# A change to a kernel

A Trainium2 kernel in Tile. Each change is traced through the code before it is run; then its result is given, and at the end why.

## The inputs

The reference program's inputs, by name, type and shape:

~~~text
x: float32 [2, 512, 64, 64]
L0_conv_W_q: float32 [512, 512]
L0_conv_b_q: float32 [512]
L0_conv_W_kv: float32 [512, 1024]
L0_conv_b_kv: float32 [1024]
L0_conv_temperature: float32 [8, 1, 1]
L0_conv_query_embedding: float32 [8, 1, 64]
L0_conv_learnable_tokens: float32 [8, 64, 9]
L0_conv_learnable_bias: float32 [8, 1, 9]
L0_conv_W_sr: float32 [512, 512]
L0_conv_b_sr: float32 [512]
L0_conv_ln_g: float32 [512]
L0_conv_ln_b: float32 [512]
L0_conv_W_proj: float32 [512, 512]
L0_conv_b_proj: float32 [512]
L1_conv_w_q: float32 [512, 512]
L1_conv_w_off1: float32 [64]
L1_conv_b_off1: float32 [64]
L1_conv_w_off2: float32 [2, 64]
L1_conv_w_kv: float32 [1024, 512]
L1_conv_w_out: float32 [512, 512]
L1_conv_b_out: float32 [512]
L2_conv_w1: float32 [32, 512]
L2_conv_b1: float32 [32]
L2_conv_w2: float32 [512, 32]
L2_conv_b2: float32 [512]
L3_conv_Wq: float32 [512, 512]
L3_conv_Wk: float32 [512, 512]
L3_conv_Wv: float32 [512, 512]
L3_conv_Wo: float32 [512, 512]
L3_conv_proj: float32 [256, 64]
~~~

## The kernel

This version passes the check below. Parts that the changes do not touch are left out, as marked.

~~~python
from contextlib import ExitStack
import concourse.bass as bass
import concourse.tile as tile
from concourse import mybir
from concourse._compat import with_exitstack
F32 = mybir.dt.float32
I32 = mybir.dt.int32
AF = mybir.ActivationFunctionType
ALU = mybir.AluOpType
AX = mybir.AxisListType
PSUM = bass.MemoryType.PSUM
P = 128
C = 512
KC = C // P
W = 64
N = W * W
TB = 512
NB = N // TB
NT = TB // P
# ... lines 20 to 30 stand in the diff
def bcast(ap, axis, n):
    a = ap.unsqueeze(axis)
    shape = list(a.shape)
    shape[axis] = n
    return a.to_broadcast(shape)
def in_turn(*gens):
    gens = list(gens)
    while gens:
        gens = [g for g in gens if next(g, gens) is not gens]
class General:
    risk = None
    def __init__(self, tc, cst, vec):
        self.tc, self.nc = tc, tc.nc
        self.cst, self.vec = cst, vec
        self.ident = cst[:, C_ID:C_ID + P]
        self.grp = cst[:, C_GRP:C_GRP + P]
        self.mean = cst[:, C_MEAN:C_MEAN + P]
        self.one = cst[:, C_ONE:C_ONE + P]
        self.e2 = cst[:, C_E2:C_E2 + 2]
        self.mhalf = cst[:, C_MH:C_MH + 16]
    def group_stats(self, X, sp, pp):
        nc = self.nc
        mv = sp.tile([P, KC, 2], F32, name="gn_mv")
        for kc in range(KC):
            st = sp.tile([P, NB, 6], F32, name="gn_st", bufs=2)
            for b in range(NB):
                nc.vector.bn_stats(st[:, b, :], X[:, kc, b * TB:(b + 1) * TB])
            nc.vector.bn_aggr(mv[:, kc, :], st.rearrange("p b s -> p (b s)"))
        ps = pp.tile([P, TB], F32, name="mm")
        nc.tensor.matmul(ps[:, :KC], self.grp, mv[:, :, 0], start=True, stop=True)
        nmean = sp.tile([P, KC], F32, name="gn_nmean")
        nc.scalar.mul(nmean, ps[:, :KC], -1.0)
        var = sp.tile([P, KC], F32, name="gn_var")
        nc.vector.tensor_tensor(var, mv[:, :, 0], nmean, ALU.add)
        nc.vector.tensor_tensor(var, var, var, ALU.mult)
        nc.vector.tensor_tensor(var, var, mv[:, :, 1], ALU.add)
        ps = pp.tile([P, TB], F32, name="mm")
        nc.tensor.matmul(ps[:, :KC], self.grp, var, start=True, stop=True)
        nc.vector.tensor_scalar(var, ps[:, :KC], 1e-5, None, ALU.add)
        rstd = sp.tile([P, KC], F32, name="gn_rstd")
        nc.gpsimd.tensor_tensor(rstd, var, self.mhalf[:, :KC], ALU.pow)
        return nmean, rstd, mv
    def scale_rows(self, w, rstd):
        for kc in range(KC):
            self.nc.vector.tensor_scalar(w[:, kc], w[:, kc], rstd[:, kc:kc + 1], None, ALU.mult)
    def shift_bias(self, dst, w, nmean, pp, add=None):
        nc = self.nc
        oc_n = dst.shape[1]
        ps = pp.tile([P, TB], F32, name="mm")
        for oc in range(oc_n):
            for kc in range(KC):
                nc.tensor.matmul(ps[:, oc:oc + 1], w[:, kc, oc * P:(oc + 1) * P],
                                 nmean[:, kc:kc + 1], start=(kc == 0), stop=(kc == KC - 1))
        if add is None:
            nc.vector.tensor_copy(dst, ps[:, :oc_n])
        else:
            nc.vector.tensor_tensor(dst, ps[:, :oc_n], add, ALU.add)
    def shift_row(self, dst, w, nmean, pp):
        nc = self.nc
        ps = pp.tile([P, TB], F32, name="mm")
        for kc in range(KC):
            nc.tensor.matmul(ps, nmean[:, kc:kc + 1].to_broadcast([P, P]), w[:, kc, :],
                             start=(kc == 0), stop=(kc == KC - 1))
        nc.vector.tensor_copy(dst, ps)
    def project(self, ps, w, X, blk):
        for kc in range(KC):
            self.nc.tensor.matmul(ps, w[:, kc, :], X[:, kc, blk * TB:(blk + 1) * TB],
                                  start=(kc == 0), stop=(kc == KC - 1))
    def head_norm(self, out, raw, sq, sp, pp):
        nc = self.nc
        n = raw.free_size() // P
        ps = pp.tile([P, TB], F32, name="mm")
        for t in range(n):
            nc.tensor.matmul(ps[:, 2 * t:2 * t + 2], sq[:, t * P:(t + 1) * P], self.e2,
                             start=True, stop=True)
        rn = sp.tile([P, 2 * NT], F32, name="hn_rn", bufs=2)
        nc.vector.tensor_scalar(rn[:, :2 * n], ps[:, :2 * n], 1e-24, None, ALU.max)
        nc.gpsimd.tensor_tensor(rn[:, :2 * n], rn[:, :2 * n], self.mhalf[:, :2 * n], ALU.pow)
        re = sp.tile([P, 2 * NT, HD], F32, name="hn_re", bufs=1)
        nc.vector.tensor_copy(re[:, :2 * n], bcast(rn[:, :2 * n], 2, HD))
        ps = pp.tile([P, TB], F32, name="mm")
        for t in range(n):
            nc.tensor.transpose(ps[:, t * P:(t + 1) * P],
                                re[:, 2 * t:2 * t + 2].rearrange("p h c -> p (h c)"), self.ident)
        src = ps[:, :n * P]
        if len(out.shape) == 3:
            src = src.rearrange("p (y x) -> p y x", x=W)
            raw = raw.rearrange("p (y x) -> p y x", x=W)
        nc.vector.tensor_tensor(out, raw, src, ALU.mult)
    def scores(self, pS, q, keys, h):
        lo = h * HD
        for t in range(NT):
            self.nc.tensor.matmul(pS[:, t, :], q[lo:lo + HD, t * P:(t + 1) * P],
                                  keys[lo:lo + HD, :], start=True, stop=True)
    def weighted(self, psO, prob, vals, h, sp, pp):
# ... lines 126 to 130 left out
            ps = pp.tile([P, TB], F32, name="mm")
# ... lines 132 to 141 left out
    def layer0(self, X, Y, sp_scale, tokT, d):
        tc, nc, vec = self.tc, self.nc, self.vec
        with tc.tile_pool(name="l0", bufs=1) as sp:
            xs = sp.tile([P, KC, NK], F32, name="xs")
            with tc.tile_pool(name="l0a", bufs=1) as wp, \
                    tc.tile_pool(name="l0p", bufs=4, space=PSUM) as pp:
                w = wp.tile([P, KC, C], F32, name="w_sr")
                nc.sync.dma_start(w, d["W_sr"].rearrange("(kc p) o -> p kc o", p=P))
                nmean, rstd, _ = self.group_stats(X, sp, pp)
                self.pooled_tokens(X, xs, w, nmean, rstd, wp, pp)
            with tc.tile_pool(name="l0b", bufs=2) as wp, \
                    tc.tile_pool(name="l0s", bufs=2, space=PSUM) as pps, \
                    tc.tile_pool(name="l0m", bufs=3, space=PSUM) as pp, \
                    tc.tile_pool(name="l0o", bufs=1, space=PSUM) as ppo:
# ... lines 156 to 165 left out
            with tc.tile_pool(name="l0c", bufs=1) as wp, \
                    tc.tile_pool(name="l0q", bufs=4, space=PSUM) as pp:
# ... lines 168 to 173 left out
                        ps = pp.tile([P, TB], F32, name="mm")
# ... lines 175 to 181 left out
    def pooled_tokens(self, X, xs, w, nmean, rstd, wp, pp):
        nc, vec = self.nc, self.vec
        self.scale_rows(w, rstd)
        bias = wp.tile([P, KC], F32, name="b_sr")
        self.shift_bias(bias, w, nmean, pp, vec[:, V_BSR:V_BSR + KC])
        for blk in range(NB):
            for oc in range(KC):
                ps = pp.tile([P, TB], F32, name="mm")
# ... lines 190 to 195 left out
                dst = xs[:, oc, blk * 32:(blk + 1) * 32]
# ... lines 197 to 199 left out
        ps = pp.tile([P, TB], F32, name="mm")
        for kc in range(KC):
# ... lines 202 to 204 left out
        sq = wp.tile([P, KC, NK], F32, name="ln_sq")
        nc.scalar.activation(sq, xs, AF.Square)
        ps = pp.tile([P, TB], F32, name="mm")
# ... lines 208 to 214 left out
        ps = pp.tile([P, TB], F32, name="mm")
# ... lines 216 to 219 left out
        for kc in range(KC):
            nc.vector.tensor_scalar(xs[:, kc], xs[:, kc], vec[:, V_LNG + kc:V_LNG + kc + 1],
                                    vec[:, V_LNB + kc:V_LNB + kc + 1], ALU.mult, ALU.add)
    def local_chunk(self, X, Y, cc, xs, nmean, rstd, sp_scale, tokT, taps, d, wp, pps, pp, ppo):
        nc, vec = self.nc, self.vec
        c0 = cc * P
        own, halo, made = {}, {}, {}
        def setup():
            w3 = wp.tile([P, 3, KC, P], F32, name="w3")
# ... lines 229 to 231 left out
            wk, wv = w3[:, 1], w3[:, 2]
            bk = vec[:, V_BK + cc:V_BK + cc + 1]
            ps = pp.tile([P, TB], F32, name="mm")
# ... lines 235 to 239 left out
            ksq = wp.tile([P, TB], F32, name="sq", bufs=1)
# ... lines 241 to 245 left out
            ps = pp.tile([P, TB], F32, name="mm")
# ... lines 247 to 250 left out
            nc.scalar.activation(vraw[:, :NK], ps[:, :NK], AF.Identity,
                                 bias=vec[:, V_BK + KC + cc:V_BK + KC + cc + 1])
            yield
            vp = wp.tile([P, 2, P], F32, name="vp")
            ps = pp.tile([P, TB], F32, name="mm")
# ... lines 256 to 264 left out
            ps = pp.tile([P, TB], F32, name="mm")
# ... lines 266 to 273 left out
        def projected(i, blk):
            ps = pp.tile([P, TB], F32, name="mm")
# ... lines 276 to 278 left out
            sq = wp.tile([P, TB], F32, name="sq", bufs=1)
            nc.scalar.activation(sq, ps, AF.Square, bias=own["b3"][:, i:i + 1])
            return raw, sq
        def keys(blk):
# ... lines 283 to 285 left out
            raw, sq = projected(1, blk)
            yield
            ps = pp.tile([P, TB], F32, name="mm")
# ... lines 289 to 304 left out
        def prepare(blk):
            if blk == 0:
                yield from setup()
                yield from keys(0)
            if blk + 1 < NB:
                yield from keys(blk + 1)
            kx = halo[blk][0]
            raw, sq = projected(0, blk)
            yield
            qn = wp.tile([P, TB], F32, name="qn", bufs=1)
            self.head_norm(qn, raw, sq, wp, pp)
            qs = wp.tile([P, TB], F32, name="qs")
            nc.vector.tensor_scalar(qs, qn, vec[:, V_QE + cc:V_QE + cc + 1],
                                    sp_scale[:, cc:cc + 1], ALU.add, ALU.mult)
            yield
            ps = pp.tile([P, TB], F32, name="mm")
            nc.tensor.matmul(ps[:18, :], tokT[:, cc, :], qn, start=True, stop=True)
            lt = wp.tile([18, TB], F32, name="lt")
            nc.scalar.activation(lt, ps[:18, :], AF.Identity,
                                 bias=vec[:18, V_LB + cc:V_LB + cc + 1])
            ps = pp.tile([P, TB], F32, name="mm")
            for k in range(9):
                dy, dx = divmod(k, 3)
                pr = wp.tile([P, TB], F32, name="prod", bufs=3)
                nc.vector.tensor_tensor(
                    pr.rearrange("p (y x) -> p y x", x=W),
                    qs.rearrange("p (y x) -> p y x", x=W),
                    kx[:, dy:dy + 8, dx:dx + W], ALU.mult)
                nc.tensor.matmul(ps[:18, :], self.cst[:, C_TAP + 8 - k:C_TAP + 26 - k], pr,
                                 start=(k == 0), stop=(k == 8))
                if k % 3 == 2:
                    yield
            loc = wp.tile([18, TB], F32, name="loc", tag="prod", bufs=3)
            nc.scalar.copy(loc, ps[:18, :])
            ps = pp.tile([P, TB], F32, name="mm")
            for t in range(NT):
                nc.tensor.transpose(ps[:, t * 18:(t + 1) * 18], loc[:, t * P:(t + 1) * P],
                                    self.ident[:18, :18])
            locT = wp.tile([P, NT, 18], F32, name="locT")
            nc.scalar.copy(locT, ps[:, :NT * 18].rearrange("p (t k) -> p t k", k=18))
            made[blk] = qs, lt, locT
            yield
# ... lines 347 to 349 left out
            psO = ppo.tile([P, TB], F32, name="psO")
            for h in range(2):
                pS = pps.tile([P, NT, NK], F32, name="pS")
# ... lines 353 to 375 left out
            ps = pp.tile([P, TB], F32, name="mm")
# ... lines 377 to 380 left out
            acc = wp.tile([P, TB], F32, name="acc", bufs=1)
            for k in range(9):
                dy, dx = divmod(k, 3)
                ps = pp.tile([P, TB], F32, name="mm")
# ... lines 385 to 396 left out
    def layer1(self, X, Y, d):
        tc, nc, vec = self.tc, self.nc, self.vec
        wkv = Y[:, 0, :].rearrange("p (kc o) -> p kc o", kc=KC)
        wo = Y[:, 1, :KC * C].rearrange("p (kc o) -> p kc o", kc=KC)
        nc.sync.dma_start(wkv, d["w_kv1"].rearrange("(kc p) o -> p kc o", p=P))
        nc.sync.dma_start(wo, d["w_out1"].rearrange("(kc p) o -> p kc o", p=P))
        with tc.tile_pool(name="l1", bufs=1) as sp:
# ... lines 404 to 408 left out
            with tc.tile_pool(name="l1f", bufs=1) as fp:
                feats = fp.tile([P, KC, NK], F32, name="feats")
                with tc.tile_pool(name="l1a", bufs=1) as wp, \
                        tc.tile_pool(name="l1p", bufs=3, space=PSUM) as pp, \
                        tc.tile_pool(name="l1k", bufs=1, space=PSUM) as ppk:
# ... lines 414 to 420 left out
                with tc.tile_pool(name="l1q", bufs=4, space=PSUM) as pp:
                    for oc in range(KC):
                        ps = pp.tile([P, TB], F32, name="mm")
# ... lines 424 to 429 left out
                        ps = pp.tile([P, TB], F32, name="mm")
# ... lines 431 to 435 left out
            with tc.tile_pool(name="l1b", bufs=2) as wp, \
                    tc.tile_pool(name="l1s", bufs=2, space=PSUM) as pps, \
                    tc.tile_pool(name="l1m", bufs=3, space=PSUM) as pp, \
                    tc.tile_pool(name="l1o", bufs=1, space=PSUM) as ppo:
# ... lines 440 to 442 left out
                        ps = pp.tile([P, TB], F32, name="mm")
# ... lines 444 to 447 left out
                        psO = ppo.tile([P, TB], F32, name="psO")
                        for h in range(2):
                            pS = pps.tile([P, NT, NK], F32, name="pS")
# ... lines 451 to 465 left out
    def add_projected(self, X, w, att, blk, pp, bias=None):
        nc = self.nc
        for oc in range(KC):
            ps = pp.tile([P, TB], F32, name="mm")
            for kc in range(KC):
                nc.tensor.matmul(ps, w[:, kc, oc * P:(oc + 1) * P], att[:, kc, :],
                                 start=(kc == 0), stop=(kc == KC - 1))
            xx = X[:, oc, blk * TB:(blk + 1) * TB]
            if bias is None:
                nc.vector.tensor_tensor(xx, xx, ps, ALU.add)
            else:
                nc.vector.scalar_tensor_tensor(xx, ps, bias[:, oc:oc + 1], xx, ALU.add, ALU.add)
    def sample_grid(self, X, wq, bq, grid, wp, pp):
        nc, vec = self.nc, self.vec
# ... lines 480 to 486 left out
        for cc in range(KC):
            ps = pp.tile([P, TB], F32, name="mm")
# ... lines 489 to 496 left out
                ps = pp.tile([P, TB], F32, name="mm")
# ... lines 498 to 509 left out
        nc.scalar.activation(hatx, hatx, AF.Abs, bias=xneg)
        nc.scalar.activation(hatx, hatx, AF.Relu, scale=-1.0, bias=1.0)
# ... lines 512 to 514 left out
        row = wp.tile([P, C], F32, name="q_row")
        self.shift_row(row, wq, nmean, pp)
        acc = ppk.tile([P, KC, TB], F32, name="acc")
        n_t = N // P
        for t in range(n_t):
            ps = pp.tile([P, TB], F32, name="mm")
# ... lines 521 to 536 left out
    def layer2(self, X, Y, d):
        tc, nc, vec = self.tc, self.nc, self.vec
        with tc.tile_pool(name="l2", bufs=1) as sp:
# ... lines 540 to 543 left out
            with tc.tile_pool(name="l2p", bufs=2, space=PSUM) as pp:
                c0, d0, wts = self.pool_weights(X, w1, w2, sp, pp)
            with tc.tile_pool(name="l2a", bufs=8, space=PSUM) as ppa:
# ... lines 547 to 549 left out
        nc, vec = self.nc, self.vec
        nmean, rstd, mv = self.group_stats(X, sp, pp)
        gap = sp.tile([P, KC], F32, name="gap")
        nc.vector.tensor_tensor(gap, mv[:, :, 0], nmean, ALU.add)
        nc.vector.tensor_tensor(gap, gap, rstd, ALU.mult)
        ps = pp.tile([P, TB], F32, name="mm")
        for kc in range(KC):
# ... lines 557 to 560 left out
        ps = pp.tile([P, TB], F32, name="mm")
# ... lines 562 to 625 left out
                    acc = ppa.tile([P, TB], F32, name="acc")
# ... lines 627 to 632 left out
    def layer3(self, X, Y, d, dst, after_keys):
        tc, nc, vec = self.tc, self.nc, self.vec
        load = lambda w, name: nc.sync.dma_start(w, d[name].rearrange("(kc p) o -> p kc o", p=P))
        with tc.tile_pool(name="l3", bufs=1) as sp:
            proj = sp.tile([P, NK], F32, name="proj")
            nc.sync.dma_start(proj, d["proj"])
            nc.vector.tensor_scalar(proj, proj, HD ** -0.25, None, ALU.mult)
            e2h = sp.tile([P, 2], F32, name="e2h")
            nc.vector.tensor_scalar(e2h, self.e2, 0.5 * HD ** -0.5, None, ALU.mult)
            ctxm = sp.tile([P, 2, NH, HD], F32, name="ctxm")
            ksum = sp.tile([P, NH, NK], F32, name="ksum")
            with tc.tile_pool(name="l3w", bufs=2) as ww:
                wk = ww.tile([P, KC, C], F32, name="w3")
                load(wk, "Wk3")
                wv = ww.tile([P, KC, C], F32, name="w3")
                load(wv, "Wv3")
                with tc.tile_pool(name="l3a", bufs=1) as wp:
                    diag = wp.tile([P, N // P, NH], F32, name="diag")
                    with tc.tile_pool(name="l3p", bufs=2, space=PSUM) as pps, \
                            tc.tile_pool(name="l3q", bufs=4, space=PSUM) as pp:
                        nmean, rstd, _ = self.group_stats(X, sp, pp)
                        self.feature_keys(X, Y, wk, nmean, rstd, proj, e2h, diag, wp, pps, pp)
                        wq = ww.tile([P, KC, C], F32, name="w3")
                        load(wq, "Wq3")
                        self.context(X, Y, wv, nmean, rstd, proj, diag, ctxm, ksum, wp, pps, pp)
                        wo = ww.tile([P, KC, C], F32, name="w3")
                        load(wo, "Wo3")
                if after_keys:
                    after_keys()
                with tc.tile_pool(name="l3b", bufs=2) as wp, \
                        tc.tile_pool(name="l3s", bufs=2, space=PSUM) as pps, \
                        tc.tile_pool(name="l3m", bufs=3, space=PSUM) as pp, \
                        tc.tile_pool(name="l3o", bufs=1, space=PSUM) as ppo:
                    self.feature_queries(X, wq, wo, nmean, rstd, proj, e2h, ctxm, ksum, dst, wp,
                                         pps, pp, ppo)
    def feature_keys(self, X, Y, wk, nmean, rstd, proj, e2h, diag, wp, pps, pp):
        nc = self.nc
        self.scale_rows(wk, rstd)
        bk = wp.tile([P, KC], F32, name="bk3")
        self.shift_bias(bk, wk, nmean, pp)
        top = wp.tile([P, NH, NB], F32, name="top")
        for blk in range(NB):
            for cc in range(KC):
                ps = pp.tile([P, TB], F32, name="mm")
# ... lines 677 to 681 left out
                for h in range(2):
                    pS = pps.tile([P, NT, NK], F32, name="pS")
                    self.scores(pS, k, proj, h)
                    nc.vector.tensor_reduce(top[:, 2 * cc + h, blk:blk + 1], pS, AX.XY, ALU.max)
        t8 = wp.tile([P, NH], F32, name="top8")
        nc.vector.tensor_reduce(t8, top, AX.X, ALU.max)
        ps = pp.tile([P, TB], F32, name="mm")
        nc.tensor.transpose(ps[:NH, :P], t8, self.ident)
        m8 = wp.tile([NH, 1], F32, name="m8")
        nc.vector.tensor_reduce(m8, ps[:NH, :P], AX.X, ALU.max)
        ps = pp.tile([P, TB], F32, name="mm")
# ... lines 693 to 696 left out
    def half_norms(self, dst, k, e2h, wp, pp):
        nc = self.nc
        sq = wp.tile([P, TB], F32, name="sq", bufs=2)
        nc.gpsimd.tensor_tensor(sq, k, k, ALU.mult)
        ps = pp.tile([P, TB], F32, name="mm")
# ... lines 702 to 705 left out
    def context(self, X, Y, wv, nmean, rstd, proj, diag, ctxm, ksum, wp, pps, pp):
        nc = self.nc
        self.scale_rows(wv, rstd)
        row = wp.tile([P, C], F32, name="v_row")
        self.shift_row(row, wv, nmean, pp)
        acc = wp.tile([HD + 1, NH, NK], F32, name="ctx")
        for blk in range(NB):
            va = wp.tile([P, NT, NH, HD + 1], F32, name="va", bufs=2)
            nc.gpsimd.memset(va[:, :, :, HD:], 1.0)
            for t in range(NT):
                lo = blk * TB + t * P
                ps = pp.tile([P, TB], F32, name="mm")
# ... lines 718 to 722 left out
            for g in range(NH):
                pS = pps.tile([P, NT, NK], F32, name="pS")
                self.scores(pS, Y[:, g // 2, blk * TB:(blk + 1) * TB], proj, g % 2)
                kf = wp.tile([P, NT, NK], F32, name="kf", bufs=2)
                for t in range(NT):
                    nc.scalar.activation(kf[:, t, :], pS[:, t, :], AF.Exp,
                                         bias=diag[:, blk * NT + t, g:g + 1])
                nc.vector.tensor_scalar(kf, kf, 1e-4, None, ALU.add)
                ps = pp.tile([P, TB], F32, name="mm")
# ... lines 732 to 739 left out
            ps = pp.tile([P, TB], F32, name="mm")
# ... lines 741 to 745 left out
            ps = pp.tile([P, TB], F32, name="mm")
# ... lines 747 to 750 left out
    def feature_queries(self, X, wq, wo, nmean, rstd, proj, e2h, ctxm, ksum, dst, wp, pps, pp, ppo):
        nc = self.nc
        self.scale_rows(wq, rstd)
        bq = wp.tile([P, KC], F32, name="bq3", bufs=1)
        self.shift_bias(bq, wq, nmean, pp)
        for blk in range(NB):
            att = wp.tile([P, KC, TB], F32, name="att", bufs=1)
            for cc in range(KC):
                ps = pp.tile([P, TB], F32, name="mm")
# ... lines 760 to 764 left out
                psO = ppo.tile([P, TB], F32, name="psO")
                for h in range(2):
                    g = 2 * cc + h
                    pS = pps.tile([P, NT, NK], F32, name="pS")
# ... lines 769 to 772 left out
                    qf = wp.tile([P, NT, NK], F32, name="qf")
# ... lines 774 to 787 left out
            lo = blk * TB
            nc.sync.dma_start(dst[:, :, lo:lo + TB], X[:, :, lo:lo + TB])
    def softplus(self, sp):
# ... lines 791 to 793 left out
        with self.tc.tile_pool(name="spl", bufs=1) as tp:
# ... lines 795 to 808 left out
class Net(General):
    def layer1(self, X, Y, d):
        tc, nc, vec = self.tc, self.nc, self.vec
        with tc.tile_pool(name="l1", bufs=1) as sp:
            wq = sp.tile([P, KC, C], F32, name="wq1")
            nc.sync.dma_start(wq, d["w_q1"].rearrange("(kc p) o -> p kc o", p=P))
            wkv = sp.tile([P, KC, 2 * C], F32, name="wkv1")
            nc.sync.dma_start(wkv, d["w_kv1"].rearrange("(kc p) o -> p kc o", p=P))
            bq = sp.tile([P, KC], F32, name="bq1")
            feats = sp.tile([P, KC, NK], F32, name="feats")
            with tc.tile_pool(name="l1a", bufs=1) as wp, \
                    tc.tile_pool(name="l1p", bufs=4, space=PSUM) as pp, \
                    tc.tile_pool(name="l1k", bufs=1, space=PSUM) as ppk:
                grid = wp.tile([P, 2, NK], F32, name="grid")
                nc.sync.dma_start(grid, d["grid"])
                nmean, rstd, _ = self.group_stats(X, sp, pp)
                self.scale_rows(wq, rstd)
                self.shift_bias(bq, wq, nmean, pp)
                ycoord, hatx = self.sample_grid(X, wq, bq, grid, wp, pp)
                self.query_and_sample(X, Y, wq, bq, ycoord, hatx, feats, wp, pp, ppk)
            with tc.tile_pool(name="l1c", bufs=1) as late:
                keys = late.tile([P, KC, NK], F32, name="keys")
                vals = late.tile([P, 2, C], F32, name="vals")
                with tc.tile_pool(name="l1q", bufs=4, space=PSUM) as pp:
                    for oc in range(KC):
                        ps = pp.tile([P, TB], F32, name="mm")
# ... lines 835 to 838 left out
                    for t in range(2):
                        ps = pp.tile([P, TB], F32, name="mm")
                        for kc in range(KC):
                            nc.tensor.matmul(ps, feats[:, kc, t * P:(t + 1) * P], wkv[:, kc, C:],
                                             start=(kc == 0), stop=(kc == KC - 1))
                        nc.vector.tensor_copy(vals[:, t, :], ps)
                    self.product_bound(Y, keys, sp, pp)
                with tc.tile_pool(name="l1b", bufs=2) as wp, \
                        tc.tile_pool(name="l1s", bufs=5, space=PSUM) as pp, \
                        tc.tile_pool(name="l1o", bufs=2, space=PSUM) as ppo, \
                        tc.tile_pool(name="l1d", bufs=1, space=PSUM) as ppd:
                    wo = wp.tile([P, KC, C], F32, name="wo1", bufs=1)
                    nc.sync.dma_start(wo, d["w_out1"].rearrange("(kc p) o -> p kc o", p=P))
                    steps = [(blk, cc) for blk in range(NB) for cc in range(KC)]
                    probs = {}
                    for i in range(len(steps) + 2):
                        if i < len(steps):
                            blk, cc = steps[i]
                            probs[i] = self.exponentials(Y[:, cc, blk * TB:(blk + 1) * TB],
                                                         keys[:, cc, :], wp, pp)
                        if 1 <= i <= len(steps):
                            blk, cc = steps[i - 1]
                            self.attended(Y[:, cc, blk * TB:(blk + 1) * TB], probs.pop(i - 1),
                                          vals[:, :, cc * P:(cc + 1) * P], wp, ppo, ppd)
                        if i >= 2 and steps[i - 2][1] == KC - 1:
                            blk = steps[i - 2][0]
                            self.add_projected(X, wo, Y[:, :, blk * TB:(blk + 1) * TB], blk, pp,
                                               vec[:, V_BOUT:V_BOUT + KC])
    def query_and_sample(self, X, Y, wq, bq, ycoord, hatx, feats, wp, pp, ppk):
        nc = self.nc
        acc = ppk.tile([P, KC, TB], F32, name="acc")
        n_t = N // P
        yneg = wp.tile([P, n_t], F32, name="yneg")
        nc.vector.tensor_scalar(yneg, self.cst[:, C_Y:C_Y + n_t], -1.0, None, ALU.mult)
        nc.vector.tensor_scalar(hatx, hatx, -1.0, None, ALU.mult)
        def query(blk):
            for cc in range(KC):
                ps = pp.tile([P, TB], F32, name="mm")
                self.project(ps, wq[:, :, cc * P:(cc + 1) * P], X, blk)
                nc.scalar.activation(Y[:, cc, blk * TB:(blk + 1) * TB], ps, AF.Identity,
                                     bias=bq[:, cc:cc + 1])
        query(0)
        for blk in range(NB):
            if blk + 1 < NB:
                query(blk + 1)
            for t in range(blk * NT, (blk + 1) * NT):
                wt = wp.tile([P, NH, NK], F32, name="wt", bufs=2)
                nc.scalar.activation(wt, ycoord, AF.Abs, bias=yneg[:, t:t + 1])
                nc.vector.tensor_scalar(wt, wt, -1.0, 0.0, ALU.add, ALU.min)
                nc.vector.tensor_tensor(wt, wt, hatx, ALU.mult)
                ps = pp.tile([P, TB], F32, name="mm")
                for cc in range(KC):
                    nc.tensor.transpose(ps[:, cc * P:(cc + 1) * P], Y[:, cc, t * P:(t + 1) * P],
                                        self.ident)
                q = wp.tile([P, C], F32, name="q_tok", bufs=2)
                nc.scalar.copy(q, ps)
                for g in range(NH):
                    cc, lo = g // 2, (g % 2) * HD
                    nc.tensor.matmul(acc[lo:lo + HD, cc, :NK], q[:, g * HD:(g + 1) * HD],
                                     wt[:, g, :], start=(t == 0), stop=(t == n_t - 1))
        nc.vector.tensor_copy(feats, acc[:, :, :NK])
    def product_bound(self, q, keys, sp, pp):
        nc = self.nc
        top = sp.tile([P, KC, 2], F32, name="top_qk")
        nc.vector.tensor_reduce(top[:, :, 0], q, AX.X, ALU.max, apply_absolute_value=True)
        nc.vector.tensor_reduce(top[:, :, 1], keys, AX.X, ALU.max, apply_absolute_value=True)
        nc.vector.tensor_tensor(top[:, :, 0], top[:, :, 0], top[:, :, 1], ALU.mult)
        ps = pp.tile([P, TB], F32, name="mm")
        nc.tensor.matmul(ps[:2, :KC], self.e2, top[:, :, 0], start=True, stop=True)
        self.at_most(ps[:2, :KC])
# ... lines 909 to 915 stand in the diff
        prob = [[wp.tile([P, TB], F32, name="prob", bufs=8) for _ in range(2)] for _ in range(2)]
        for j in range(2):
            pS = [pp.tile([P, TB], F32, name="mm") for _ in range(2)]
            for h in range(2):
                nc.tensor.matmul(pS[h], keys[h * HD:(h + 1) * HD, j * P:(j + 1) * P],
                                 q[h * HD:(h + 1) * HD, :], start=True, stop=True)
            for h in range(2):
                nc.scalar.activation(prob[h][j], pS[h], AF.Exp)
        total = [wp.tile([P, TB], F32, name="total", bufs=4) for _ in range(2)]
        for h in range(2):
            nc.gpsimd.tensor_tensor(total[h], prob[h][0], prob[h][1], ALU.add)
        return prob, total
    def attended(self, out, made, vals, wp, ppo, ppd):
        nc = self.nc
        prob, total = made
        psO = ppo.tile([P, TB], F32, name="psO")
        for j in range(2):
            for h in range(2):
                nc.tensor.matmul(psO[h * HD:(h + 1) * HD, :], vals[:, j, h * HD:(h + 1) * HD],
                                 prob[h][j], start=(j == 0), stop=(j == 1))
        psD = ppd.tile([P, TB], F32, name="psD")
        for h in range(2):
            nc.tensor.matmul(psD[h * HD:(h + 1) * HD, :], self.one[:, :HD], total[h], start=True,
                             stop=True)
# ... lines 940 to 945 stand in the diff
            top = sp.tile([P, 1], F32, name="top_risk")
            nc.vector.tensor_reduce(top, self.risk, AX.X, ALU.max)
            ps = pp.tile([P, TB], F32, name="mm")
            nc.tensor.transpose(ps[:1, :P], top, self.ident)
            nc.vector.tensor_reduce(top[:1, :], ps[:1, :P], AX.X, ALU.max)
        nc.vector.tensor_scalar(top[:1, :], top[:1, :], limit, None, ALU.is_gt)
        whole = sp.tile([1, 1], I32, name="whole_risk")
        nc.vector.tensor_copy(whole, top[:1, :])
        return nc.values_load(whole[0:1, 0:1])
@with_exitstack
def tile_net(ctx: ExitStack, tc: tile.TileContext, d, out, layers=4, batches=2, limit=LIMIT):
    nc = tc.nc
    cp = ctx.enter_context(tc.tile_pool(name="const", bufs=1))
    cst = cp.tile([P, C_N], F32, name="cst")
    nc.sync.dma_start(cst, d["cst"])
    vec = cp.tile([P, V_N], F32, name="vec")
    nc.sync.dma_start(vec, d["vec"])
    tokT = cp.tile([P, KC, 18], F32, name="tokT")
    nc.sync.dma_start(tokT, d["tok"])
    sp_scale = General(tc, cst, vec).softplus(cp)
    net = Net(tc, cst, vec)
    net.risk, net.risks = cp.tile([P, RISKS], F32, name="risk"), 0
    nc.vector.memset(net.risk, 0.0)
    whole_net(tc, net, d, out, sp_scale, tokT, layers, batches)
    with tc.If(net.risky(cp, limit) > 0):
        whole_net(tc, General(tc, cst, vec), d, out, sp_scale, tokT, layers, batches)
@with_exitstack
def whole_net(ctx: ExitStack, tc: tile.TileContext, net, d, out, sp_scale, tokT, layers, batches):
    nc = tc.nc
    bp = ctx.enter_context(tc.tile_pool(name="images", bufs=1))
    big = [bp.tile([P, KC, N], F32, name=f"big{i}") for i in range(2)]
    def load(X, b):
        src = d["x"][b].rearrange("(kc p) h w -> p kc (h w)", p=P)
        for kc in range(KC):
            nc.sync.dma_start(X[:, kc, :], src[:, kc, :])
    load(big[0], 0)
    for b in range(batches):
        X, Y = big[b % 2], big[(b + 1) % 2]
        dst = out[b].rearrange("(kc p) h w -> p kc (h w)", p=P)
        net.layer0(X, Y, sp_scale, tokT, d)
        if layers > 1:
            net.layer1(X, Y, d)
        if layers > 2:
            net.layer2(X, Y, d)
        if layers > 3:
            net.layer3(X, Y, d, dst, (lambda: load(Y, b + 1)) if b + 1 < batches else None)
        else:
            for kc in range(KC):
                nc.sync.dma_start(dst[:, kc, :], X[:, kc, :])
            if b + 1 < batches:
                load(Y, b + 1)
def arrays_of(i):
    import numpy as np
    f = np.float32
    p = np.arange(P)
    cst = np.zeros((P, C_N), f)
    cst[:, C_ID:C_ID + P] = np.eye(P)
    cst[:, C_GRP:C_GRP + P] = (p[:, None] // 16 == p[None, :] // 16) / 16
    cst[:, C_MEAN:C_MEAN + P] = 1 / 512
    cst[:, C_ONE:C_ONE + P] = 1
    cst[:, C_E2:C_E2 + 2] = p[:, None] // HD == np.arange(2)
    cst[:HD, C_TAP + 8] = 1
    cst[HD:, C_TAP + 17] = 1
# ... lines 1009 to 1014 stand in the diff
        return v.reshape(-1, P).T
    vec = np.zeros((P, V_N), f)
    b_kv = a["L0_conv_b_kv"]
    vec[:, V_BQ:V_BQ + 4] = cols(a["L0_conv_b_q"])
    vec[:, V_BK:V_BK + 8] = cols(b_kv)
    vec[:, V_BSR:V_BSR + 4] = cols(a["L0_conv_b_sr"])
    vec[:, V_LNG:V_LNG + 4] = cols(a["L0_conv_ln_g"])
    vec[:, V_LNB:V_LNB + 4] = cols(a["L0_conv_ln_b"])
    vec[:, V_QE:V_QE + 4] = cols(a["L0_conv_query_embedding"])
    vec[:, V_TEMP:V_TEMP + 4] = cols(np.repeat(a["L0_conv_temperature"].reshape(-1), HD))
    vec[:, V_WOFF] = np.tile(a["L1_conv_w_off1"], 2)
    vec[:, V_BOFF] = np.tile(a["L1_conv_b_off1"], 2)
    vec[:, V_BOUT:V_BOUT + 4] = cols(a["L1_conv_b_out"])
    vec[:, V_B2:V_B2 + 4] = cols(a["L2_conv_b2"])
    vec[:32, V_B1] = a["L2_conv_b1"]
    vec[:18, V_LB:V_LB + 4] = a["L0_conv_learnable_bias"].reshape(KC, 18).T
    vec[:, V_WOFF2:V_WOFF2 + 2] = np.tile(a["L1_conv_w_off2"].T, (2, 1))
    taps = (np.arange(18)[:, None, None]
            == 9 * (p[None, None, :] // HD) + np.arange(9)[None, :, None]).astype(f)
    tok = np.zeros((P, KC, 18), f)
    t = a["L0_conv_learnable_tokens"].reshape(KC, 2, HD, 9).transpose(1, 2, 0, 3)
    tok[:HD, :, :9] = t[0]
    tok[HD:, :, 9:] = t[1]
    arrays = {
        "x": a["x"], "cst": cst, "grid": np.broadcast_to(g, (P, 2, NK)).astype(f),
        "vec": vec, "tok": tok,
        "taps": taps, "bproj_row": a["L0_conv_b_proj"][None, :],
        "W_q": a["L0_conv_W_q"], "W_kv": a["L0_conv_W_kv"], "W_sr": a["L0_conv_W_sr"],
        "W_proj": a["L0_conv_W_proj"],
        "w_q1": a["L1_conv_w_q"].T, "w_kv1": a["L1_conv_w_kv"].T, "w_out1": a["L1_conv_w_out"].T,
        "w1": a["L2_conv_w1"].T, "w2": a["L2_conv_w2"].T,
        "Wq3": a["L3_conv_Wq"], "Wk3": a["L3_conv_Wk"], "Wv3": a["L3_conv_Wv"],
        "Wo3": a["L3_conv_Wo"], "proj": np.tile(a["L3_conv_proj"].T, (2, 1)),
    }
    return {f"in_{k}": np.ascontiguousarray(v) for k, v in arrays.items()}
def build(arrays, layers=4, batches=2, limit=LIMIT):
    import concourse.bacc as bacc
    nc = bacc.Bacc("TRN2", target_bir_lowering=False, num_devices=1)
    d = {k[3:]: nc.dram_tensor(k, v.shape, mybir.dt.from_np(v.dtype), kind="ExternalInput").ap()
         for k, v in arrays.items()}
    out = nc.dram_tensor("out", (2, C, W, W), F32, kind="ExternalOutput").ap()
# ... lines 1056 to 1058 left out
def kernel(**inputs):
    from concourse.bass_utils import run_bass_kernel_spmd
# ... lines 1061 to 1063 left out
~~~

## The check

Each version is built for the chip and then run in the instruction-level simulator with its race detector on. The run must end, and the outputs must be finite and agree with the reference within bounds. A version can fail by a data race, a semaphore race, a deadlock, NaN or inf, wrong values, a read of memory that it has not written, or a refusal by the build. The simulator fills memory that was never written with NaN and refuses most reads of bytes that still belong to an earlier tile. Tile gives a tile its slot at its first write; tiles of one tag take their slots in the order in which the code first writes them, while other ready work may be reordered; a deadlock over slots is found when the kernel is built.

## Change 1, to the kernel above

~~~diff
--- before.py
+++ after.py
@@ -20,11 +20,11 @@
 NH = 8
 HD = 64
 NK = 256
-LIMIT = 40.0
+LIMIT = 30.0
 RISKS = 16
-C_ID, C_GRP, C_MEAN, C_ONE, C_E2, C_TAP, C_Y, C_X, C_MH = (
-    0, 128, 256, 384, 512, 514, 540, 572, 573)
-C_N = 589
+C_ID, C_GRP, C_MEAN, C_ONE, C_E2, C_TAP, C_Y, C_X, C_MH, C_ROW = (
+    0, 128, 256, 384, 512, 514, 540, 572, 573, 589)
+C_N = 717
 V_BQ, V_BK, V_BSR, V_LNG, V_LNB, V_QE, V_TEMP = 0, 4, 12, 16, 20, 24, 28
 V_WOFF, V_BOFF, V_BOUT, V_B2, V_B1, V_LB, V_WOFF2 = 32, 33, 34, 38, 42, 43, 47
 V_N = 49
@@ -909,7 +909,9 @@
     def at_most(self, bounds):
         nc = self.nc
         n = bounds.shape[0]
-        nc.vector.tensor_reduce(self.risk[:n, self.risks:self.risks + 1], bounds, AX.X, ALU.max)
+        nc.vector.tensor_reduce(self.risk[:n, self.risks:self.risks + 1], bounds,
+                                (AX.X, AX.XY, AX.XYZ)[len(bounds.shape) - 2], ALU.max,
+                                apply_absolute_value=True)
         self.risks += 1
     def exponentials(self, q, keys, wp, pp):
         nc = self.nc
@@ -940,6 +942,286 @@
         r = wp.tile([P, TB], F32, name="recip")
         nc.vector.reciprocal(r, psD)
         nc.vector.tensor_tensor(out, psO, r, ALU.mult)
+    def layer3(self, X, Y, d, dst, after_keys):
+        tc, nc, vec = self.tc, self.nc, self.vec
+        load = lambda w, name: nc.sync.dma_start(w, d[name].rearrange("(kc p) o -> p kc o", p=P))
+        with tc.tile_pool(name="l3", bufs=1) as sp:
+            proj = sp.tile([P, NK], F32, name="proj")
+            nc.sync.dma_start(proj, d["proj"])
+            nc.vector.tensor_scalar(proj, proj, HD ** -0.25, None, ALU.mult)
+            e2h = sp.tile([P, 32], F32, name="e2h")
+            nc.vector.memset(e2h, 0.0)
+            nc.vector.tensor_scalar(e2h[:, :2], self.e2, 0.5 * HD ** -0.5, None, ALU.mult)
+            ctxm = sp.tile([P, 2, NH, HD], F32, name="ctxm")
+            ksum = sp.tile([P, 2, NH], F32, name="ksum")
+            ends = sp.tile([P, 2, P], F32, name="ends")
+            with tc.tile_pool(name="l3w", bufs=2) as ww:
+                wk = ww.tile([P, KC, C], F32, name="w3")
+                load(wk, "Wk3")
+                wv = ww.tile([P, KC, C], F32, name="w3")
+                load(wv, "Wv3")
+                with tc.tile_pool(name="l3a", bufs=2) as wp, \
+                        tc.tile_pool(name="l3p", bufs=8, space=PSUM) as pp:
+                    nmean, rstd, mv = self.group_stats(X, sp, pp)
+                    self.key_context(X, Y, wk, wv, nmean, rstd, mv, proj, e2h, ctxm, ksum, wp, pp)
+                    self.context_ends(ctxm, ksum, ends, wp, pp)
+                if after_keys:
+                    after_keys()
+                wq = ww.tile([P, KC, C], F32, name="w3")
+                load(wq, "Wq3")
+                wo = ww.tile([P, KC, C], F32, name="w3")
+                load(wo, "Wo3")
+                with tc.tile_pool(name="l3b", bufs=2) as wp, \
+                        tc.tile_pool(name="l3m", bufs=5, space=PSUM) as pp, \
+                        tc.tile_pool(name="l3o", bufs=2, space=PSUM) as ppo, \
+                        tc.tile_pool(name="l3d", bufs=1, space=PSUM) as ppd:
+                    self.query_outputs(X, wq, wo, nmean, rstd, proj, e2h, ctxm, ksum, ends, dst,
+                                       wp, pp, ppo, ppd)
+    def projected_squares(self, X, w, bias, blk, out, sqs, wp, pp):
+        nc = self.nc
+        for cc in range(KC):
+            ps = pp.tile([P, TB], F32, name="mm")
+            self.project(ps, w[:, :, cc * P:(cc + 1) * P], X, blk)
+            k = out[:, cc, :]
+            nc.scalar.activation(k, ps, AF.Identity, bias=bias[:, cc:cc + 1])
+            sq = wp.tile([P, TB], F32, name="sq", bufs=4)
+            nc.gpsimd.tensor_tensor(sq, k, k, ALU.mult)
+            sqs.append(sq)
+            yield
+    def half_norm_columns(self, sqs, e2h, wp, pp):
+        nc = self.nc
+        ps = pp.tile([P, TB], F32, name="mm")
+        for cc in range(KC):
+            nc.tensor.matmul(ps[32 * cc:32 * cc + 32, :], e2h, sqs[cc], start=True, stop=True)
+        rows = sqs[0]
+        nc.scalar.copy(rows, ps)
+        ps = pp.tile([P, TB], F32, name="mm")
+        for t in range(NT):
+            nc.tensor.transpose(ps[:, t * P:(t + 1) * P], rows[:, t * P:(t + 1) * P], self.ident)
+        return ps.rearrange("p (t c r) -> p t c r", t=NT, r=32)[:, :, :, :2]
+    def token_scores(self, k, proj, pp):
+        nc = self.nc
+        pS = [[], []]
+        for i in range(2):
+            for h in range(2):
+                pS[h].append(pp.tile([P, 2, NK], F32, name="mm"))
+            for t in range(2):
+                for h in range(2):
+                    lo = h * HD
+                    tok = (2 * i + t) * P
+                    nc.tensor.matmul(pS[h][i][:, t, :], k[lo:lo + HD, tok:tok + P],
+                                     proj[lo:lo + HD, :], start=True, stop=True)
+        return pS
+    def key_context(self, X, Y, wk, wv, nmean, rstd, mv, proj, e2h, ctxm, ksum, wp, pp):
+        nc = self.nc
+        lent = [Y[:, i // 2, i % 2 * 4 * TB:(i % 2 + 1) * 4 * TB] for i in range(8)]
+        self.scale_rows(wk, rstd)
+        self.scale_rows(wv, rstd)
+        bk = wp.tile([P, KC], F32, name="bk3", bufs=1)
+        self.shift_bias(bk, wk, nmean, pp)
+        row = wp.tile([P, C], F32, name="v_row", bufs=1)
+        self.shift_row(row, wv, nmean, pp)
+        gap = wp.tile([P, KC], F32, name="gap3", bufs=1)
+        nc.vector.tensor_tensor(gap, mv[:, :, 0], nmean, ALU.add)
+        vmean = wp.tile([P, C], F32, name="v_mean", bufs=1)
+        self.shift_row(vmean, wv, gap, pp)
+        top = wp.tile([P, NH, 2 * NB], F32, name="top", bufs=1)
+        acc = wp.tile([P, KC, NK], F32, name="ctx_acc", bufs=1)
+        asum = wp.tile([P, 2, NK], F32, name="ctx_sum", bufs=1)
+        nc.gpsimd.memset(asum, 0.0)
+        made = {}
+        def prepare(blk):
+            ks, sqs = wp.tile([P, KC, TB], F32, name="k"), []
+            yield from self.projected_squares(X, wk, bk, blk, ks, sqs, wp, pp)
+            cols = self.half_norm_columns(sqs, e2h, wp, pp)
+            ed = wp.tile([P, NT, NH], F32, name="ed")
+            nc.scalar.activation(ed.rearrange("p t (c h) -> p t c h", h=2), cols, AF.Exp,
+                                 scale=-1.0)
+            va = lent[blk % 2].rearrange("p (t h c) -> p t h c", t=NT, h=NH)
+            for t in range(NT):
+                yield
+                lo = blk * TB + t * P
+                ps = pp.tile([P, TB], F32, name="mm")
+                for kc in range(KC):
+                    nc.tensor.matmul(ps, X[:, kc, lo:lo + P], wv[:, kc, :], start=(kc == 0),
+                                     stop=(kc == KC - 1))
+                v = va[:, t].rearrange("p h c -> p (h c)")
+                nc.vector.tensor_tensor(v, ps, row, ALU.add)
+                nc.gpsimd.tensor_tensor(va[:, t], va[:, t], bcast(ed[:, t, :], 2, HD), ALU.mult)
+            made[blk] = ks, ed, va
+            yield
+        def contract(blk):
+            ks, ed, va = made.pop(blk)
+            kf = {}
+            for cc in range(KC):
+                pS = self.token_scores(ks[:, cc], proj, pp)
+                for h in range(2):
+                    f = lent[2 + cc]
+                    f = f[:, h * 2 * TB:(h + 1) * 2 * TB].rearrange("p (t m) -> p t m", t=NT)
+                    kf[2 * cc + h] = f
+                    for i in range(2):
+                        nc.vector.tensor_reduce(
+                            top[:, 2 * cc + h, 2 * blk + i:2 * blk + i + 1], pS[h][i], AX.XY,
+                            ALU.max)
+                        nc.scalar.activation(f[:, 2 * i:2 * i + 2, :], pS[h][i], AF.Exp)
+                yield
+                ps = pp.tile([P, TB], F32, name="mm")
+                for t in range(NT):
+                    for h in range(2):
+                        nc.tensor.matmul(ps[h * HD:(h + 1) * HD, :NK], va[:, t, 2 * cc + h, :],
+                                         kf[2 * cc + h][:, t, :], start=(t == 0),
+                                         stop=(t == NT - 1))
+                if blk == 0:
+                    nc.vector.tensor_copy(acc[:, cc, :], ps[:, :NK])
+                else:
+                    nc.vector.tensor_tensor(acc[:, cc, :], acc[:, cc, :], ps[:, :NK], ALU.add)
+                if cc % 2:
+                    ps = pp.tile([P, TB], F32, name="mm")
+                    for t in range(NT):
+                        for i in range(4):
+                            g = 2 * cc - 2 + i
+                            nc.tensor.matmul(ps[32 * i:32 * i + 1, :NK], ed[:, t, g:g + 1],
+                                             kf[g][:, t, :], start=(t == 0), stop=(t == NT - 1))
+                    for i in range(4):
+                        dst = asum[32 * i:32 * i + 1, cc // 2, :]
+                        if blk == 0:
+                            nc.vector.tensor_copy(dst, ps[32 * i:32 * i + 1, :NK])
+                        else:
+                            nc.vector.tensor_tensor(dst, dst, ps[32 * i:32 * i + 1, :NK], ALU.add)
+                yield
+        in_turn(prepare(0))
+        for blk in range(NB):
+            in_turn(contract(blk), *([prepare(blk + 1)] if blk + 1 < NB else []))
+        t8 = wp.tile([P, NH], F32, name="top8", bufs=1)
+        nc.vector.tensor_reduce(t8, top, AX.X, ALU.max)
+        ps = pp.tile([P, TB], F32, name="mm")
+        nc.tensor.transpose(ps[:NH, :P], t8, self.ident)
+        m8 = wp.tile([NH, 1], F32, name="m8", bufs=1)
+        nc.vector.tensor_reduce(m8, ps[:NH, :P], AX.X, ALU.max)
+        ps = pp.tile([P, TB], F32, name="mm")
+        nc.tensor.matmul(ps[:, :NH], m8.to_broadcast([NH, P]), self.ident[:NH, :NH], start=True,
+                         stop=True)
+        self.at_most(ps[:, :NH])
+        lost = wp.tile([P, NH], F32, name="lost", bufs=1)
+        nc.scalar.activation(lost, ps[:, :NH], AF.Exp)
+        nc.vector.tensor_scalar(lost, lost, 1e-4 * N, None, ALU.mult)
+        lv = wp.tile([P, NH, HD], F32, name="lost_v", bufs=1)
+        nc.vector.tensor_tensor(lv, vmean.rearrange("p (h c) -> p h c", c=HD), bcast(lost, 2, HD),
+                                ALU.mult)
+        for j in range(2):
+            ps = pp.tile([P, TB], F32, name="mm")
+            for cc in range(KC):
+                nc.tensor.transpose(ps[:, cc * P:(cc + 1) * P], acc[:, cc, j * P:(j + 1) * P],
+                                    self.ident)
+            nc.vector.tensor_tensor(ctxm[:, j], ps.rearrange("p (h c) -> p h c", c=HD), lv,
+                                    ALU.add)
+            ps = pp.tile([P, TB], F32, name="mm")
+            for u in range(2):
+                nc.tensor.transpose(ps[:, u * P:(u + 1) * P], asum[:, u, j * P:(j + 1) * P],
+                                    self.ident)
+            nc.vector.tensor_tensor(
+                ksum[:, j, :].rearrange("p (u i) -> p u i", i=4),
+                ps[:, :2 * P].rearrange("p (u i z) -> p u i z", u=2, z=32)[:, :, :, 0],
+                lost.rearrange("p (u i) -> p u i", i=4), ALU.add)
+    def context_ends(self, ctxm, ksum, ends, wp, pp):
+        nc = self.nc
+        for i, src in enumerate((ctxm, bcast(ksum, 3, HD))):
+            ps = pp.tile([P, TB], F32, name="mm")
+            for j in range(2):
+                nc.tensor.matmul(ps, self.one, src[:, j], start=(j == 0),
+                                 stop=(j == 1))
+            for cc in range(KC):
+                q = slice(32 * cc, 32 * cc + 32)
+                nc.vector.scalar_tensor_tensor(ends[q, i, :], ps[q, cc * P:(cc + 1) * P], 1e-4,
+                                               self.cst[q, C_ROW:C_ROW + P], ALU.mult, ALU.mult)
+    def query_outputs(self, X, wq, wo, nmean, rstd, proj, e2h, ctxm, ksum, ends, dst, wp, pp, ppo,
+                      ppd):
+        nc = self.nc
+        self.scale_rows(wq, rstd)
+        bq = wp.tile([P, KC], F32, name="bq3", bufs=1)
+        self.shift_bias(bq, wq, nmean, pp)
+        tops = wp.tile([P, N // P, NH], F32, name="tops", bufs=1)
+        lost = wp.tile([P, N // P, NH], F32, name="losts", bufs=1)
+        wide = [wp.tile([P, NT, P], F32, name=f"wide{i}", bufs=1) for i in range(2)]
+        for w in wide:
+            nc.gpsimd.memset(w, 0.0)
+        made = {}
+        def prepare(blk):
+            qs, sqs = wp.tile([P, KC, TB], F32, name="q"), []
+            ts = slice(blk * NT, (blk + 1) * NT)
+            for _ in self.projected_squares(X, wq, bq, blk, qs, sqs, wp, pp):
+                yield
+                cc = len(sqs) - 1
+                pS = self.token_scores(qs[:, cc], proj, pp)
+                for h in range(2):
+                    for i in range(2):
+                        lo = blk * NT + 2 * i
+                        nc.vector.tensor_reduce(tops[:, lo:lo + 2, 2 * cc + h:2 * cc + h + 1],
+                                                pS[h][i], AX.X, ALU.max)
+                yield
+            cols = self.half_norm_columns(sqs, e2h, wp, pp)
+            nc.vector.tensor_tensor(lost[:, ts].rearrange("p t (c h) -> p t c h", h=2), cols,
+                                    tops[:, ts].rearrange("p t (c h) -> p t c h", h=2), ALU.add)
+            w = wide[blk % 2]
+            nc.scalar.activation(w.rearrange("p t (c r) -> p t c r", r=32)[:, :, :, :2],
+                                 lost[:, ts].rearrange("p t (c h) -> p t c h", h=2), AF.Exp)
+            yield
+            ps = pp.tile([P, TB], F32, name="mm")
+            for t in range(NT):
+                nc.tensor.transpose(ps[:, t * P:(t + 1) * P], w[:, t, :], self.ident)
+            rows = wp.tile([P, TB], F32, name="lost_rows")
+            nc.scalar.copy(rows, ps)
+            made[blk] = qs, rows
+            yield
+        def attend(blk):
+            qs, rows = made.pop(blk)
+            made_f = {}
+            for i in range(KC + 1):
+                if i < KC:
+                    made_f[i] = self.query_features(qs[:, i], proj, wp, pp)
+                    yield
+                if i:
+                    cc = i - 1
+                    f = made_f.pop(cc)
+                    psD = ppd.tile([P, TB], F32, name="psD")
+                    psO = ppo.tile([P, TB], F32, name="psO")
+                    r2 = slice(32 * cc, 32 * cc + 2)
+                    for i2, ps in ((1, psD), (0, psO)):
+                        for h in range(2):
+                            ch = slice(h * HD, (h + 1) * HD)
+                            nc.tensor.matmul(ps[ch, :], ends[r2, i2, ch], rows[r2, :], start=True,
+                                             stop=False)
+                    for ps, src in ((psD, bcast(ksum, 3, HD)), (psO, ctxm)):
+                        for j in range(2):
+                            for h in range(2):
+                                nc.tensor.matmul(ps[h * HD:(h + 1) * HD, :],
+                                                 src[:, j, 2 * cc + h, :], f[h][j], start=False,
+                                                 stop=(j == 1))
+                    r = wp.tile([P, TB], F32, name="recip", bufs=1)
+                    nc.vector.reciprocal(r, psD)
+                    nc.vector.tensor_tensor(qs[:, cc, :], psO, r, ALU.mult)
+                    yield
+            self.add_projected(X, wo, qs, blk, pp)
+            lo = blk * TB
+            nc.sync.dma_start(dst[:, :, lo:lo + TB], X[:, :, lo:lo + TB])
+            yield
+        in_turn(prepare(0))
+        for blk in range(NB):
+            in_turn(attend(blk), *([prepare(blk + 1)] if blk + 1 < NB else []))
+        self.at_most(tops)
+        self.at_most(lost)
+    def query_features(self, q, proj, wp, pp):
+        nc = self.nc
+        f = [[wp.tile([P, TB], F32, name="qf", bufs=8) for _ in range(2)] for _ in range(2)]
+        for j in range(2):
+            pS = [pp.tile([P, TB], F32, name="mm") for _ in range(2)]
+            for h in range(2):
+                lo = h * HD
+                nc.tensor.matmul(pS[h], proj[lo:lo + HD, j * P:(j + 1) * P], q[lo:lo + HD, :],
+                                 start=True, stop=True)
+            for h in range(2):
+                nc.scalar.activation(f[h][j], pS[h], AF.Exp)
+        return f
     def risky(self, sp, limit):
         nc = self.nc
         with self.tc.tile_pool(name="risk", bufs=1, space=PSUM) as pp:
@@ -1009,6 +1291,7 @@
     cst[:, C_Y:C_Y + 32] = 2 * np.arange(32) + p[:, None] // W
     cst[:, C_X] = p % W
     cst[:, C_MH:C_MH + 16] = -0.5
+    cst[:, C_ROW:C_ROW + P] = p[:, None] % 32 == p[None, :] // HD
     g = np.stack(np.meshgrid(np.arange(16), np.arange(16), indexing="ij")).reshape(1, 2, NK)
     a = {k: np.asarray(v) for k, v in i.items()}
     def cols(v):
~~~

### Trace

1. The diff, hunk by hunk.
 - Constants: `LIMIT` goes from 40 to 30; `C_ROW` = 589 and `C_N` = 717 are set.
 - `at_most`: picks an axis by rank and takes absolute values into `self.risk`.
 - `Net.layer3`: pools l3, l3w, l3a/l3b; PSUM tags "mm" (8, later 5), "psO" (2), "psD" (1).
 - Key side: `projected_squares`, `half_norm_columns`, `token_scores`, `key_context` with `lent` views of `Y`, and `context_ends`.
 - Query side: `query_outputs`, `query_features`, with tags q, sq, qf, recip, lost_rows and wide0/1.
 - Host: columns `C_ROW:C_ROW+P` are filled.

2. Constants. 573 + 16 = 589 and 589 + 128 = 717, so the new columns overlap nothing. `cst` is zeroed at width `C_N`, filled on the host and loaded whole. In C_ROW, row 32cc selects columns 0–63 and row 32cc+1 selects 64–127. The slice `self.cst[q, C_ROW:C_ROW + P]` reads bytes the load wrote.

3. `at_most`. Printed ranks are 2 (`ps[:2, :KC]`, `ps[:, :NH]`) and 3 (`tops`, `lost`), giving X and XY. The visible calls use one column for layer1 and three for layer3, per batch: 8 of 16. `risk` is memset first. Are `tops` and `lost` complete? `lo = blk*NT + 2*i` gives 0, 2 at blk 0, 16, 18 at blk 4 and 28, 30 at blk 7, each two wide, for g = 0..7. All 32×8 columns exist, and `lost[:, ts]` also covers 0..31.

4. SBUF space in the query phase, in bytes per partition.
 - Images: 2×65536 = 131072.
 - Visible constants, rounded to 32: 2880 + 224 + 288 + 32 + 64, with the two later risk tiles 64, is 3552.
 - l3: 1024 + 128 + 4096 + 64 + 1024 = 6336; group statistics 32 + 384 + 96 = 512; together 6848.
 - l3w: 16384.
 - l3b: bq3 32, tops 1024, losts 1024, wide 4096, q 16384, sq 8192, lost_rows 4096, qf 16384, recip 2048, which is 53280.
 - The sum is 211136, against 224−16 = about 208 KiB, about 212,800. The margin is about 1,700 bytes. `softplus` is partly left out; its visible pool is scoped, and small [P, KC] tiles would fit.
 - l3a holds about 37.7 KB, so the key phase is smaller.

5. PSUM space. Key phase: 8×2 KiB banks. Query phase: 5 + 2 + 1 = 8. `context_ends` allocates from the key pool. The earlier layers' `with` blocks have ended.

6. `half_norm_columns`. `e2h` is [128,32], memset to zero and then given its first two columns. The four matmuls write partitions 0–31, 32–63, 64–95 and 96–127, each with start=True. Does a later start damage an earlier strip? The Trainium skill's PSUM page makes a zero region one bank by the quadrants written, so the strips are independent. All 128 rows are written before `nc.scalar.copy(rows, ps)`. `rows` overwrites `sqs[0]` after its matmul read, a tracked write after read. The transposed column is t*128 + 32c + r; the returned view selects r = 0, 1. Its t step, 128, equals 4×32.

7. `lent`. Index i gives `Y[:, i//2, (i%2)*2048 : ...]`. `va` uses 0 and 1 alternately; kf uses 2..5, each half 1024 = 4×256. At blk 0, va is lent[0] while prepare(1) writes lent[1]; contract(0) has been fully traced before prepare(2) writes lent[0]. At blk 7 contract reads lent[1]. Can score features of the next block overwrite unread ones? The same AP is tracked, so activation waits for the matmul reads. `after_keys()` is traced after the last use, and its DMA receives the dependency.

8. `token_scores`. For i = 0, 1, tiles h0 and h1 are separate banks. Row tile 0 writes only pS[0][i] and row tile 64 only pS[1][i]. This matters because the tiling rule forbids different row tiles in one bank concurrently. Tokens are (2i+t)*128: 0, 128, 256, 384. The second start within a bank clears bits, yet nothing is later added to t=0. `query_features` likewise gives each h its own bank.

9. Context groups. In `ps[h*HD:(h+1)*HD, :NK]` t runs 0..3 with h inside; the two open groups lie in quadrants 0–1 and 2–3. The sum groups write partitions 0, 32, 64, 96, one quadrant each, so `start=(t == 0)` clears no neighbour. Are unwritten PSUM rows read? Copies take only `32*i:32*i+1`. `asum` was memset, so its full transpose reads no NaN. Its transposed column u*128 + 32i is g = 4u+i, matching g = 2cc−2+i for cc = 1 and 3 under `cc // 2`.

10. Algebra on keys. The printed General path forms exp(score+diag)+1e-4. The new form scales a head by exp(m): sum of exp(s)exp(−n)v plus 1e-4·exp(m)·N·mean(v). `gap` = mean + nmean, so `vmean` is the projected mean with wv already row-scaled. `lost` carries 1e-4*N. `ksum` receives the same term with v = 1. The lines building General's diag are left out; m is the score maximum from `top8`, the same quantity General reduces. `top` columns 2blk+i cover 0..15.

11. `context_ends`. The ones matmul sums features over 2×128 rows and puts the sum on every partition. With rhs [P,8,64], free size 512 equals the output's. Each quadrant keeps `ps[q, cc*P:(cc+1)*P]` times the mask, so row 32cc+h holds head 2cc+h only. Every byte of `ends` is written by four quadrants times i = 0, 1. PSUM supplies one operand; the SBUF one starts in the same quadrant as the output.

12. Query side. `wide` is memset, and exp fills r = 0, 1 with norm + max. After transpose, row 32cc+h is that head over 512 tokens. `ends[r2, i2, ch]` has K = 2 at partition 96 for cc = 3: the TensorE page permits 96. psD and psO open with start=True on the 64-partition halves, then full K=128 matmuls add with start=False. Is this a row-tile conflict? At one cc both K=2 matmuls share a row group and the K=128 ones use all groups; no other row tile writes that bank before its release. i2=1 goes to psD and pairs with `ksum`; i2=0 to psO with `ctxm`.

13. Slots. F0; F1 then use F0; F2 then use F1: at most eight qf tiles are live at once. The fifth feature set does not exist because `i < KC`. "mm" tiles are consumed before each generator yields, so five slots cannot be held against a later reader. psD, one slot, is freed by `reciprocal`, and `recip` by the following multiply. q and lost_rows have two slots for blocks blk and blk+1; prepare(blk+2) starts after attend(blk) ends. sq needs four, all freed within prepare.

14. In-place use. `qs[:, cc, :]` is overwritten after features cc are made, and attend reads `qs[:, cc+1]` only in its own column. `add_projected` changes X block blk; prepare(blk+1) reads only block blk+1. `wq` and `wo` reuse the w3 slots after wk and wv are finished.

15. Wide values. Exponents are unshifted. If a bound exceeds 30, General reruns; overflow would require scores beyond that bound, and no printed input suggests that.

16. Weighing. No ordering, slot or coverage fault was found. The riskiest new access is the partition-96 K=2 pair feeding psD/psO, closed by the masked complete write of `ends` and the full transpose into `rows`. Residual risk lies in the margin of about 1,700 bytes, operand-shape checks by the builder and rounding. The forecast is a pass.

Verdict before the run: it passes the check (chance of passing: 77 in 100).

### Result

The version passed the check. It also gave the right result on a Trainium2 chip.

## Why change 1 passed

A near version failed with a data race:

~~~text
PsumBankConflict: PSUM bank conflict (core 0): PE WRITE(mm_13499) and the earlier PE WRITE(mm_13499) both use PSUM bank 0, partitions 0-31, and nothing orders them: the earlier instruction is PE instruction #5439 and engine PE is only synchronized with PE instructions through #5432. PSUM collision: two Tensor Engine matmuls from different row tiles (stationary operands at SBUF partitions 0 and 32, tiling mode 32x128) write the same PSUM bank quadrant (partitions 0-127 and 0-127) without ordering. The PE array runs different row tiles of one tiling mode concurrently; on trn2 this is NRT error 1004 (PSUM_COLLISION) at 4 or more fp32 columns per matmul and silently wrong sums at 1-2 columns.
[cut]
~~~

From that version to this one (the hunks that bear on the fault; 2 others are left out):

~~~diff
--- before.py
+++ after.py
@@ -1029,4 +1029,5 @@
         acc = wp.tile([P, KC, NK], F32, name="ctx_acc", bufs=1)
         asum = wp.tile([P, 2, NK], F32, name="ctx_sum", bufs=1)
+        nc.gpsimd.memset(asum, 0.0)
         made = {}
         def prepare(blk):
@@ -1116,10 +1117,11 @@
                                     ALU.add)
             ps = pp.tile([P, TB], F32, name="mm")
-            for i in range(4):
-                for u in range(2):
-                    nc.tensor.matmul(ps[:, 4 * u + i:4 * u + i + 1],
-                                     asum[32 * i:32 * i + 1, u, j * P:(j + 1) * P],
-                                     self.one[32 * i:32 * i + 1, :1], start=True, stop=True)
-            nc.vector.tensor_tensor(ksum[:, j, :], ps[:, :NH], lost, ALU.add)
+            for u in range(2):
+                nc.tensor.transpose(ps[:, u * P:(u + 1) * P], asum[:, u, j * P:(j + 1) * P],
+                                    self.ident)
+            nc.vector.tensor_tensor(
+                ksum[:, j, :].rearrange("p (u i) -> p u i", i=4),
+                ps[:, :2 * P].rearrange("p (u i z) -> p u i z", u=2, z=32)[:, :, :, 0],
+                lost.rearrange("p (u i) -> p u i", i=4), ALU.add)
     def context_ends(self, ctxm, ksum, ends, wp, pp):
         nc = self.nc
~~~

The easiest place to break is the regrouping of `asum`. Its sums sit at partitions 0, 32, 64 and 96 and must end up in `ksum`. This version moves them with `nc.tensor.transpose(ps[:, u * P:(u + 1) * P], asum[:, u, j * P:(j + 1) * P], self.ident)`. Each transpose uses all 128 rows, so no two row tiles meet in the bank. `nc.gpsimd.memset(asum, 0.0)` goes with it, since the full transpose also reads the 124 rows that no sum writes.

The near version read `asum[32 * i:32 * i + 1, u, j * P:(j + 1) * P]` as the stationary operand, one row at partition 32i, and wrote columns of one `ps`. Going from i = 0 to i = 1 moves the row tile from partition 0 to 32 with the bank unchanged. The message names `mm_13499` and partitions 0 and 32. It does not print the source line, but its tiling mode 32x128 and its partitions 0-127 fit this one-row operand of 128 columns, and the version without these matmuls passed.

The deciding rule is in both the message and the Trainium skill's PSUM page: different row tiles of one tiling mode must not write the same PSUM bank quadrant at the same time, and software must order them. `token_scores` obeys it with a separate bank per `h`. In `attend`, all small-row matmuls of one `cc` start at partition 32cc, and the single psD slot is read by `reciprocal` before the next `cc` takes it.

The trace in hindsight. The forecast was right. Steps 8, 9 and 12 decided it: 8 and 12 apply the row-tile rule to `token_scores` and `ends`, and 9 follows `asum` from memset to transpose. For the transpose of `asum`, step 9 tests only for NaN and index order, so the row-tile rule was not applied where the near version broke. The sums in step 4 recount to 211136 bytes and a margin of about 1,700. Step 4 rested on the left-out part of `softplus`, step 10 on left-out diag lines, and step 15 on a guess about the inputs. The result settles the doubts about space, operand shapes and rounding for the tested inputs; the chip run also gave the right result.

To carry over. When sums parked at partitions 0, 32, 64 and 96 are gathered by TensorE, check whether matmuls with stationary operands at different row tiles write one PSUM bank without ordering. If a full-height transpose replaces them, check that every row it reads has been written.
